# A change to a kernel

A Trainium2 kernel in raw Bass. Each change is traced through the code before it is run; then its result is given, and at the end why.

## The inputs

From the reference program:

~~~python
kernel_name = 'mk_gnn_preln_d2_gnn_r32_069f83'
~~~

The reference program's inputs, by name, type and shape:

~~~text
x: float32 [3125, 256]
src: int32 [50000]
dst: int32 [50000]
edge_type_16: int32 [50000]
edge_weight1: float32 [50000, 1]
L0_gnn_W_pool: float32 [256, 256]
L0_gnn_b_pool: float32 [256]
L0_gnn_W_self: float32 [256, 256]
L0_gnn_b_self: float32 [256]
L0_gnn_W_neigh: float32 [256, 256]
L0_gnn_b_neigh: float32 [256]
L1_gnn_task_embedding: float32 [256]
L1_gnn_edge_emb: float32 [16, 256]
L1_gnn_msg_W: float32 [256, 256]
L1_gnn_msg_b: float32 [256]
L1_gnn_att_W1: float32 [1024, 256]
L1_gnn_att_b1: float32 [256]
L1_gnn_att_W2: float32 [256, 1]
L1_gnn_att_b2: float32 [1]
L1_gnn_edge_scale: float32 []
L1_gnn_ma_W1: float32 [256, 512]
L1_gnn_ma_b1: float32 [512]
L1_gnn_ma_W2: float32 [512, 512]
L1_gnn_ma_b2: float32 [512]
L1_gnn_up_W1: float32 [512, 256]
L1_gnn_up_b1: float32 [256]
L1_gnn_up_W2: float32 [256, 256]
L1_gnn_up_b2: float32 [256]
L1_gnn_ua_W1: float32 [256, 512]
L1_gnn_ua_b1: float32 [512]
L1_gnn_ua_W2: float32 [512, 512]
L1_gnn_ua_b2: float32 [512]
L1_gnn_ln_g: float32 [256]
L1_gnn_ln_b: float32 [256]
~~~

## The kernel

This version passes the check below. Parts that the changes do not touch are left out, as marked.

~~~python
import concourse.bass as bass
from concourse import mybir
from contextlib import ExitStack
from itertools import count
def gnn_two_layers(nc, A, out):
    fp32, bf16, i32 = mybir.dt.float32, mybir.dt.bfloat16, mybir.dt.int32
    ALU, ACT, AX = mybir.AluOpType, mybir.ActivationFunctionType, mybir.AxisListType
    P = 128
    N, D = A["x"].shape
    E = A["src"].shape[0]
    TY = A["L1_gnn_edge_emb"].shape[0]
    WIN = P - TY
    NT = -(-N // WIN)
    LAST = N - (NT - 1) * WIN
    GN = 4
    NG = NT // GN
# ... lines 17 to 23 left out
    SG = 4
# ... lines 25 to 61 left out
    with top:
        def sbt(name, shape, dt, ctx=top):
            return ctx.enter_context(nc.sbuf_tensor(name, shape, dt))
        ps = top.enter_context(nc.psum_tensor("ps", [P, 8 * 512], fp32))
# ... lines 66 to 86 left out
        def bank(b, n=1):
            return ps[:, b * 512:(b + n) * 512]
# ... lines 89 to 108 left out
        with b1:
# ... lines 110 to 113 left out
            def sem(name):
                first_sems.append(nc.alloc_semaphore(name))
                return first_sems[-1]
# ... lines 117 to 174 left out
            def _(eng):
# ... lines 176 to 190 left out
                for i in range(NG):
                    for n, (k0, k1) in enumerate(halves_of(i)):
                        eng.wait_ge(hpo_ready, i + n + 1)
                        rows = slice((i * GN + k0) * WIN, (i * GN + k1) * WIN)
# ... lines 195 to 200 left out
            def _(eng):
# ... lines 202 to 207 left out
                eng.activation(wpT[:, :], bank(7), ACT.Copy).then_inc(wT_ready, 1)
# ... lines 209 to 212 left out
                for i in range(NG + 2):
# ... lines 214 to 221 left out
                    if 1 <= i <= NG:
# ... lines 223 to 226 left out
                        eng.activation(hT[(i - 1) % 2][:, :].rearrange("p (k c) -> p k c", k=GN), src, ACT.Copy).then_inc(hT_ready, 1)
# ... lines 228 to 278 left out
            def _(eng):
# ... lines 280 to 305 left out
                def scales(i):
                    g = slice(i * GN, (i + 1) * GN)
# ... lines 308 to 330 left out
        def has(g):
            return 0 <= g < NGR
        def wait(eng, sem, n):
            if n > 0:
                eng.wait_ge(sem, n)
# ... lines 336 to 339 left out
        def windows(eng, g):
            n = next(load_no)
            regs = [eng.alloc_register(name=f"win{n}_{k}") for k in range(SG)]
# ... lines 343 to 362 left out
        with b2:
# ... lines 364 to 607 left out
            def _(eng):
# ... lines 609 to 620 left out
                for n, w in enumerate((wsT, wn)):
                    eng.wait_ge(wT_ps, n + 1)
                    eng.activation(w[:, :], bank(n), ACT.Copy).then_inc(wT_ready, 1)
                eng.wait_ge(wT_ready, 2)
                for j in range(CH):
# ... lines 626 to 630 left out
                    eng.activation(weighted_at(j), row_at(j), ACT.Copy, scale=chain_w[:, j:j + 1]).then_inc(gw_ready, 1)
                    i = at(j, X_PUT, XS, NG)
                    if i is not None:
# ... lines 634 to 637 left out
                        eng.activation(hT[i % 2][:, :].rearrange("p (k c) -> p k c", k=GN), src, ACT.Copy).then_inc(hT_ready, 1)
# ... lines 639 to 645 left out
                eng.activation(carry, bank(5)[:, 0:D], ACT.Copy).then_inc(carried, 1)
# ... lines 647 to 786 left out
            def _(eng):
# ... lines 788 to 828 left out
                def split_nodes(part):
                    if part == 0:
                        after(eng.tensor_scalar(quo[:, :], own[:, :], 1.0 / WIN, 0.5 / WIN - 0.5, ALU.mult, ALU.add))
                        after(eng.tensor_copy(part_i[:, :], quo[:, :]))
                    if part == 1:
# ... lines 834 to 836 left out
                    if part == 2:
                        after(eng.tensor_scalar(off[:, :], low[:, :], 0.0, None, ALU.is_lt))
                        after(eng.tensor_tensor(quo[:, :], quo[:, :], off[:, :], ALU.subtract))
                    if part == 3:
                        after(eng.tensor_scalar(off[:, :], low[:, :], float(WIN), None, ALU.is_ge))
                        after(eng.tensor_tensor(quo[:, :], quo[:, :], off[:, :], ALU.add))
                    if part == 4:
# ... lines 844 to 858 left out
                def slots(part):
                    if part == 0:
# ... lines 861 to 864 left out
                    if part == 1:
                        after(eng.tensor_tensor(nsl[:, :], s_f[:, 1:NT + 1], s_f[:, 0:NT], ALU.subtract))
# ... lines 867 to 870 left out
                    if part == 2:
# ... lines 872 to 878 left out
                    if part == 3:
# ... lines 880 to 885 left out
                        after(eng.tensor_tensor(cp[:, :], jf[:, :], cp[:, :], ALU.subtract))
# ... lines 887 to 889 left out
                def batch(q):
# ... lines 891 to 895 left out
                    jj = slice(q * BJ, q * BJ + n)
# ... lines 897 to 900 left out
                def weights(part):
                    if part == 0:
# ... lines 903 to 908 left out
                    if part == 1:
# ... lines 910 to 921 left out
                    if part == 2:
# ... lines 923 to 927 left out
                        after(eng.tensor_tensor(rres, rsb, rpart[:, 0:D], ALU.subtract))
                    if part == 3:
                        after(eng.tensor_copy(rpart[:, D:2 * D], rres))
                        after(eng.tensor_tensor(rres2, rres, rpart[:, D:2 * D], ALU.subtract))
                        after(eng.tensor_copy(rpart[:, 2 * D:3 * D], rres2))
                    if part == 4:
# ... lines 934 to 936 left out
                    if part == 5:
                        eng.wait_ge(tps, 5)
                        eng.tensor_copy(em[:, :], bank(5)[0:TY, 0:D]).then_inc(em_taken, 1)
                def tie():
                    first = slice(0, 1)
# ... lines 942 to 950 left out
                def ends(part):
                    if part == 0:
                        eng.wait_ge(hot_used, NBJ)
                        eng.tensor_copy(cnt_n[:, :], bank(2)[0:WIN, 0:NT]).then_inc(cnt_taken, 1)
                    if part == 1:
# ... lines 956 to 961 left out
                        after(eng.tensor_tensor(end_f[:, :], end_f[:, :], end_t[:, :], ALU.subtract))
                        after(eng.tensor_tensor(end_f[:, :], bank(0)[0:WIN, 0:NT], end_f[:, :], ALU.add))
                    if part == 2:
# ... lines 965 to 969 left out
                        late = slice(GN, NT)
                        after(eng.scalar_tensor_tensor(out=end_t[:, late], in0=bank(0)[0:WIN, 2 * NT + GN:3 * NT], scalar=float(P * CH),
                                                       in1=end_f[:, late], op0=ALU.add, op1=ALU.subtract))
# ... lines 973 to 1017 left out
                    o = hf * (P + 1)
                    eng.tensor_tensor_scan(run[:, o + 1:o + P + 1], link[:, :], bank(4)[:, hf * P:(hf + 1) * P], -NEG,
                                           ALU.add, ALU.max).then_inc(ran, 1)
                eng.wait_ge(tied_ready, GN)
            for old in first_sems:
                nc.release_semaphore(old)
        chains.close()
        qw = sbt("qw", [P, NT * 3 * D], bf16)
        qw3 = qw[:, :].rearrange("p (w c) -> p w c", w=NT)
        lng = sbt("lng", [WIN, D], fp32)
        power = sbt("power", [WIN, 8], fp32)
        b34 = ExitStack()
        with b34:
            def s(name, shape, dt):
                return sbt(name, shape, dt, b34)
            def sem(name):
                return b34.enter_context(nc.semaphore(name))
            RING = 6
            LAG = 3
            KG = 2
            gbuf = s("gbuf", [P, (RING - 1) * SG * SW], fp32)
            gath = [gbuf[:, r * SG * SW:(r + 1) * SG * SW] for r in range(RING - 1)] + [attw[:, :]]
            pm = [gbuf[:, r * GN * 2 * D:(r + 1) * GN * 2 * D] for r in range(2)]
            h, hb, ngb = ([gbuf[0:WIN, (4 + 2 * n + r) * GN * D:(5 + 2 * n + r) * GN * D] for r in range(2)] for n in range(3))
            placed = s("placed", [P, 3 * SG * WIN], fp32)
            place = [placed[:, r * SG * WIN:(r + 1) * SG * WIN] for r in range(3)]
            qr = placed[0:WIN, 0:GN * D]
            qr3 = qr.rearrange("p (k d) -> p k d", k=GN)
            key = [wn[:, :].bitcast(bf16), s("key", [P, KG * GW], bf16)[:, :]]
            hot = [halves[:, 0:GW], halves[:, GW:2 * GW]]
            logit = [s(f"logit{r}", [P, SG], fp32) for r in range(3)]
            onec = cols[:, 0:1]
            ramp = bank(7)[:, AW:AW + P]
            pnum = bank(7)[:, AW + P:AW + P + 1]
            upb2, lnb, st, mv, ve, rs, nb = (acc[0:WIN, a:b] for a, b in zip(SMALL[:-2], SMALL[1:-1]))
            st3 = st.rearrange("p (t c) -> p t c", t=NT)
            mv3 = mv.rearrange("p (t c) -> p t c", t=NT)
            chosen = sem("chosen")
            mended = sem("mended")
            mend_out = sem("mend_out")
            merged = sem("merged")
            n_turned = sem("n_turned")
            n_put = sem("n_put")
            types_in = sem("types_in")
            consts_in = sem("consts_in")
            n_ready = sem("n_ready")
            x1_ready = sem("x1_ready")
            bn = sem("bn_b")
            power_set = sem("power_set")
            var_ready = sem("var_ready_b")
            rs_ready = sem("rs_ready_b")
            nb_ready = sem("nb_ready_b")
            h_ready = sem("h_ready_b")
            hb_ready = sem("hb_ready")
            hb_out = [sem(f"hb_out{r}") for r in range(2)]
            t_ready = sem("t_ready_b")
            hT_ready = sem("hT_ready_b")
            pm_ready = sem("pm_ready")
# ... lines 1076 to 1086 stand in the diff
            one_set = sem("one_set")
            ramp_set = sem("ramp_set")
            got = [sem(f"got1_{r}") for r in range(RING)]
            key_in = [sem(f"key_in{r}") for r in range(2)]
            hot_ready = sem("hot_ready")
            z_ready = sem("z_ready")
            p_added = sem("p_added")
            gelu_ready = sem("gelu_ready")
            logit_ready = sem("logit_ready")
            delta_ready = sem("delta_ready")
            ew_ready = sem("ew_ready")
            match_ready = sem("match_ready")
            place_ready = sem("place_ready")
            sums_ready = sem("sums_ready")
            summed = sem("summed1")
            u_ready = sem("u_ready4")
            u_out = sem("u_out4")
            em_in = sem("em_in")
            acc3 = acc[:, 0:NT * AW].rearrange("p (w c) -> p w c", c=AW)
            block = b34.enter_context(nc.Block())
            U0, US = 6, 7
            assert U0 + US * (NT // 2 - 1) + 1 < NGR
            def pair_of(g):
                return (g - U0) // US if g >= U0 and (g - U0) % US == 0 and (g - U0) // US < NT // 2 else None
            def nodes(n0, n1, half):
                return up[:, half * NT * WIN + n0:half * NT * WIN + n1]
            def pair_cols(p, half):
                return nodes(p * 2 * WIN, (p + 1) * 2 * WIN, half).rearrange("p (k n) -> p k n", k=2)
            NM = NT * WIN
            def tiles_of(i):
                first, last = i * GN * WIN // P, (i + 1) * GN * WIN // P
                return range(first, last if i < NG - 1 else -(-NM // P))
            def nodes_in(m):
                return min(P, NM - m * P)
            def by_act(i):
                return sum((len(tiles_of(n)) + 1) // 2 for n in range(i))
            def by_vec(i):
                return sum(len(tiles_of(n)) // 2 for n in range(i))
            def slots_in(g):
                return min(SG, USED - g * SG)
            def p_by_vector(g, k):
                return slots_in(g) == SG and k == SG - 1
            def gath3(r):
                return gath[r].rearrange("p (k c) -> p k c", k=SG)
            def node_rows_of(i):
                return first_rows(i) if i < 2 else ngb[i % 2]
            QE = 1
            qf = qw[:, QE * GN * (3 * D):].bitcast(fp32)
            o_row = GW * FLD
            nat = qf[0:NGR, 0:o_row]
# ... lines 1137 to 1142 stand in the diff
                return t.rearrange("p (k d) -> p k d", k=GN)
            def pm_parts(i):
                return [(0, len(tiles_of(i)))] if i < NG - 1 else [(0, 2), (2, 3), (3, 4)]
            assert len(tiles_of(NG - 1)) == GN and max(len(tiles_of(i)) for i in range(NG)) <= GN
            def put_all(eng):
                for r in range(2):
                    eng.wait_ge(hb_out[r], 16 * len(range(r, NG, 2)))
                    eng.wait_ge(pm_out[r], 16 * sum(len(pm_parts(i)) for i in range(r, NG, 2)))
            @block.sync
            def _(eng):
                eng.wait_ge(mended, 1)
                eng.dma_start(hist_d[P * CH + 1:P * CH + 1 + P, :], mend).then_inc(mend_out, 16)
                eng.wait_ge(ngot[1], 16 * GN)
                eng.dma_start(upb2, prow(A["L1_gnn_up_b2"], WIN)).then_inc(consts_in, 16)
                eng.dma_start(lnb, prow(A["L1_gnn_ln_b"], WIN)).then_inc(consts_in, 16)
                eng.dma_start(lng[:, :], prow(A["L1_gnn_ln_g"], WIN)).then_inc(consts_in, 16)
                for i in range(NG):
                    rows = slice(i * GN * WIN, (i + 1) * GN * WIN)
                    eng.wait_ge(hb_ready, i + 1)
                    eng.dma_start(hb_d[rows, :].rearrange("(k p) d -> p k d", p=WIN), rows_by_k(hb[i % 2])).then_inc(hb_out[i % 2], 16)
                    for k0, k1 in pm_parts(i):
                        eng.wait_ge(pm_a, by_act(i) + (k1 + 1) // 2)
                        eng.wait_ge(pm_v, by_vec(i) + k1 // 2)
                        m0, m1 = tiles_of(i)[k0], tiles_of(i)[k1 - 1] + 1
                        n = nodes_in(m1 - 1)
                        eng.dma_start(pm_d[m0 * P:(m1 - 1) * P + n, :].rearrange("(k p) d -> p k d", p=n),
                                      rows_by_k(pm[i % 2])[0:n, k0:k1, :]).then_inc(pm_out[i % 2], 16)
                    if i == REC_AT:
                        eng.wait_ge(nat_in, 16 * SG)
                        eng.dma_start(qw3[WIN:P, :, :], bc(rpart, NT)).then_inc(types_in, 16)
                    if i == FLD_AT:
                        eng.wait_ge(rows_ready, 2)
                        for d, t in ((node_row_d, row_n), (type_row_d, row_t)):
                            for g0, g1 in ((0, EVEN), (EVEN, NGR)):
                                eng.dma_start(d.rearrange("(g e) -> g e", g=NGR)[g0:g1, :], t[g0:g1, :]).then_inc(rows_out, 16)
                eng.wait_ge(rows_out, 64)
                eng.wait_ge(n_ready, NG)
                eng.dma_start(acc3[WIN:P, :, 0:D], bc(em[:, :], NT)).then_inc(em_in, 16)
                for n, g in enumerate(range(0, NGR, KG)):
                    if n >= 2:
                        eng.wait_ge(hot_ready, g - KG)
                    cols_n = (min(g + KG, NGR) - g) * GW
                    key_r = key[n % 2][:, 0:cols_n]
                    eng.dma_start(key_r[0:WIN, :], prow(node_row_d[g * GW:g * GW + cols_n], WIN)).then_inc(key_in[n % 2], 16)
                    eng.dma_start(key_r[WIN:P, :], prow(type_row_d[g * GW:g * GW + cols_n], TY)).then_inc(key_in[n % 2], 16)
                eng.wait_ge(types_in, 16)
                eng.wait_ge(em_in, 16)
                eng.wait_ge(consts_in, 48)
                put_all(eng)
            @block.gpsimd
            def _(eng):
                def root(i):
                    g = slice(i * GN, (i + 1) * GN)
                    eng.wait_ge(var_ready, i + 1)
                    eng.tensor_tensor(rs[:, g], ve[:, g], power[:, 0:GN], ALU.pow).then_inc(rs_ready, 1)
                eng.memset(power[:, :], -0.5).then_inc(power_set, 1)
                eng.wait_ge(power_set, 1)
                eng.wait_ge(fld_out, 16)
                eng.wait_ge(want_ready, 1)
                eng.wait_ge(want_in, 16)
                for k in range(SG):
                    eng.indirect_dma_start(nat[:, k * P * FLD:(k + 1) * P * FLD], None, slots_d,
                                           bass.IndirectOffsetOnAxis(ap=want[0:NGR, k:k + 1], axis=0)).then_inc(nat_in, 16)
                eng.wait_ge(mend_out, 16)
                node_rows(eng, 1, first_rows(1))
                for i in range(NG):
                    if i + 2 < NG:
                        if i >= 2:
                            eng.wait_ge(n_turned, i + 1)
                        node_rows(eng, i + 2, ngb[i % 2])
                    root(i)
                eng.wait_ge(n_ready, NG)
                eng.wait_ge(hb_ready, NG)
                eng.wait_ge(x_biased, NG)
                eng.memset(acc[0:WIN, :], 0.0).then_inc(acc_zero, 1)
                eng.wait_ge(n_turned, NG)
                eng.wait_ge(t_ready, NG)
                put_all(eng)
# ... lines 1221 to 1227 stand in the diff
                        eng.indirect_dma_start(gath3(g % RING)[:, k, 0:2 * D], None, pm_d[:, :],
                                               bass.IndirectOffsetOnAxis(ap=srcs[:, g * SG + k:g * SG + k + 1], axis=0))\
                           .then_inc(got[g % RING], 16)
            @block.tensor
            def _(eng):
                def choose():
                    for k in range(GN):
                        t = k
                        ins = eng.matmul(bank(0, 2)[0:WIN, k * D:(k + 1) * D], tied[:, t * WIN:(t + 1) * WIN], carry, start=True, stop=True)
                    ins.then_inc(chosen, 1)
                def turn_n(i):
                    if i == 0:
                        eng.wait_ge(merged, 1)
                    else:
# ... lines 1242 to 1248 stand in the diff
                                                node_rows_of(i)[:, k * D + hf * P:k * D + hf * P + P], ident[0:WIN, 0:WIN])
                    ins.then_inc(n_turned, 1)
                def neigh(i):
                    eng.wait_ge(n_put, i + 1)
                    if i >= 1:
                        eng.wait_ge(x1_ready, i)
                    for k in range(GN):
                        for hf in range(2):
                            at = (i * GN + k) * ACW0 + hf * WIN
                            ins = eng.matmul(bank(0, 2)[0:WIN, k * D:(k + 1) * D], acc[:, at:at + WIN],
                                             wn[:, hf * D:(hf + 1) * D], start=hf == 0, stop=hf == 1)
                    ins.then_inc(n_ready, 1)
                def turn_h(i):
                    eng.wait_ge(h_ready, i + 1)
                    if i >= 1:
                        eng.wait_ge(pm_a, by_act(i - 1) + 1)
                        eng.wait_ge(pm_v, by_vec(i - 1) + 1)
                    for k in range(GN):
                        for hf in range(2):
                            ins = eng.transpose(bank(4, 2)[:, k * 256 + hf * WIN:k * 256 + (hf + 1) * WIN],
                                                h[i % 2][:, k * D + hf * P:k * D + hf * P + P], ident[0:WIN, 0:WIN])
                    ins.then_inc(t_ready, 1)
                def messages(i):
                    eng.wait_ge(hT_ready, i + 1)
                    for k, m in enumerate(tiles_of(i)):
                        if i >= 1 and k == 2:
                            eng.wait_ge(pm_a, by_act(i))
                        if i >= 1 and k == 3:
                            eng.wait_ge(pm_v, by_vec(i))
                        n = nodes_in(m)
                        for half, w in enumerate((attw[:, 0:2 * D], mc[:, :])):
                            for hf in range(2):
                                ins = eng.matmul(bank(4 + k)[0:n, half * D:(half + 1) * D], nodes(m * P, m * P + n, hf),
                                                 w[:, hf * D:(hf + 1) * D], start=hf == 0, stop=hf == 1)
# ... lines 1283 to 1298 stand in the diff
                    eng.wait_ge(flds_ready, 1)
                    for f, b in enumerate((2, 3, 0)):
                        for k in range(SG):
                            ins = eng.transpose(bank(b)[:, k * NGR:(k + 1) * NGR],
                                                nat3[:, k * P:(k + 1) * P, f], ident[0:NGR, 0:NGR])
                        ins.then_inc(cols_ready, 1)
                def keep_warm(n, b=6):
                    for _ in range(n):
                        eng.matmul(bank(b)[:, 0:P], ident[:, :], ident[:, :], start=True, stop=True)
                choose()
                keep_warm(12)
                turn_n(0)
                neigh(0)
                keep_warm(10)
                turn_n(1)
                neigh(1)
                for i in range(NG):
                    if i == COL_AT:
                        turn_fields()
                    turn_h(i)
                    if i + 2 < NG:
                        turn_n(i + 2)
                    messages(i)
                    if i + 2 < NG:
                        neigh(i + 2)
                    if 1 <= i <= QE:
                        keys_q(i - 1)
# ... lines 1326 to 1332 stand in the diff
                    if has(g):
                        w = windows(eng, g)
                        wait(eng, logit_ready, g - 1)
                        if pair_of(g - 1) is not None:
                            eng.wait_ge(u_out, pair_of(g - 1) + 1)
                        eng.wait_ge(hot_ready, g + 1)
                        eng.wait_ge(got[r], n * (16 * SG) + 16 * slots_in(g))
                        for k in range(slots_in(g)):
                            to = bank(2 * (g % 2), 2)[:, k * D:(k + 1) * D]
                            for part in range(3):
                                ins = eng.matmul(to, hot[g % 2][:, k * P:(k + 1) * P],
                                           qw[:, bass.ds(w[k] * (3 * D) + part * D, D)], start=part == 0,
                                           stop=part == 2 and p_by_vector(g, k))
                            if not p_by_vector(g, k):
                                ins = eng.matmul(to, ident[:, :], gath3(r)[:, k, 0:D], start=False, stop=True)
                            if k == slots_in(g) - 1:
                                ins.then_inc(z_ready, 2 - k // 2)
                            elif k % 2 == 1:
                                ins.then_inc(z_ready, 1)
                    p = pair_of(g)
                    if p is not None:
                        eng.wait_ge(logit_ready, g)
                        for f in range(2):
                            to = bank(2 * ((g + 1) % 2))[:, f * ACW0:(f + 1) * ACW0]
                            for hf in range(2):
                                ins = eng.matmul(to, upw1[:, hf * D + f * P:hf * D + (f + 1) * P],
                                                 pair_cols(p, hf), start=hf == 0, stop=hf == 1)
                        ins.then_inc(u_ready, 1)
                    if has(g - 2):
                        q = (g - 2) % RING
                        eng.wait_ge(place_ready, g - 1)
                        for k in range(slots_in(g - 2)):
                            wait(eng, summed, (g - 3) * SG + k + 1)
                            if k == SG - 1:
                                eng.wait_ge(match_ready, min(g + 1, NGR))
                                eng.wait_ge(hot_ready, min(g + 2, NGR))
                            eng.matmul(bank(4 + k)[0:WIN, 0:AW], place[q % 3][:, k * WIN:(k + 1) * WIN],
                                       gath3(q)[:, k, D:SW], start=True, stop=True).then_inc(sums_ready, 1)
                over_groups(edge_step, RING, 2)
                eng.wait_ge(logit_ready, NGR - 1)
                keep_warm(8, 2 * ((NGR - 2) % 2))
            @block.scalar
            def _(eng):
                def put_n(i):
                    eng.wait_ge(n_turned, i + 1)
                    eng.activation(acc[:, i * GN * ACW0:(i + 1) * GN * ACW0].rearrange("p (k c) -> p k c", k=GN),
                                   bank(2, 2).rearrange("p (k c) -> p k c", k=GN)[:, :, 0:ACW0], ACT.Copy).then_inc(n_put, 1)
                def rows_h(i):
                    if i >= 2:
                        eng.wait_ge(t_ready, i - 1)
                        eng.wait_ge(hb_ready, i - 1)
                    eng.wait_ge(nb_ready, i + 1)
                    for k in range(GN):
                        t = i * GN + k
                        ins = eng.activation(h[i % 2][:, k * D:(k + 1) * D], x[:, t * D:(t + 1) * D], ACT.Relu,
                                             scale=rs[:, t:t + 1], bias=nb[:, t:t + 1])
                    ins.then_inc(h_ready, 1)
                def take(i, k):
                    if k == 0 and i >= 2:
                        eng.wait_ge(pm_out[i % 2], 16 * (i // 2))
                    m = tiles_of(i)[k]
# ... lines 1394 to 1405 stand in the diff
                for i in range(NG):
# ... lines 1407 to 1426 stand in the diff
                        for half in range(2):
                            eng.wait_ge(z_ready, g * 2 + half + 1)
                            if half == 1 and slots_in(g) == SG:
                                eng.wait_ge(p_added, g + 1)
                            zb = bank(2 * (g % 2) + half)
                            eng.activation(zb, zb, ACT.Gelu).then_inc(gelu_ready, 1)
                    p = pair_of(g)
                    if p is not None:
                        eng.wait_ge(u_ready, p + 1)
                        for f in range(2):
                            from_f = bank(2 * ((g + 1) % 2))[:, f * ACW0:(f + 1) * ACW0]
                            ins = eng.activation(pair_cols(p, f), from_f.rearrange("p (k n) -> p k n", k=2),
                                                 ACT.Identity, bias=c2[:, f:f + 1])
                        ins.then_inc(u_out, 1)
                    if has(g - 1):
                        q = (g - 1) % 3
                        eng.wait_ge(logit_ready, g)
                        eng.activation(logit[q][:, :], logit[q][:, :], ACT.Tanh, bias=b2c[:, :]).then_inc(delta_ready, 1)
                        eng.wait_ge(delta_ready, g)
                        eng.activation(logit[q][:, :], logit[q][:, :], ACT.Identity, scale=esc[:, :], bias=onec).then_inc(ew_ready, 1)
                        eng.wait_ge(ew_ready, g)
                        eng.wait_ge(match_ready, g)
                        for k in range(slots_in(g - 1)):
                            at = place[q][:, k * WIN:(k + 1) * WIN]
                            ins = eng.activation(at, at, ACT.Copy, scale=logit[q][:, k:k + 1])
                        ins.then_inc(place_ready, 1)
                over_groups(edge_step, RING, 1)
            @block.vector
            def _(eng):
                eng.memset(onec, 1.0).then_inc(one_set, 1)
                def merge():
                    eng.wait_ge(ngot[0], 16 * GN)
                    eng.wait_ge(chosen, 1)
                    for k in range(GN):
                        nk = node_rows_of(0)[:, k * D:(k + 1) * D]
                        ins = eng.scalar_tensor_tensor(out=nk, in0=bank(0, 2)[0:WIN, k * D:(k + 1) * D],
                                                       scalar=keep[:, k:k + 1], in1=nk, op0=ALU.add, op1=ALU.max)
                    ins.then_inc(merged, 1)
                def mend_rows():
                    eng.wait_ge(mend_in, 16)
                    eng.tensor_tensor(mend, mend, carry, ALU.max).then_inc(mended, 1)
                def rows_x(i):
                    eng.wait_ge(n_ready, i + 1)
                    xg = x[:, i * GN * D:(i + 1) * GN * D]
                    eng.tensor_tensor(xg, bank(0, 2)[0:WIN, :], xg, ALU.add).then_inc(x1_ready, 1)
                    eng.wait_ge(x1_ready, i + 1)
                    for t in range(i * GN, (i + 1) * GN):
                        ins = eng.bn_stats(st3[:, t, :], x[:, t * D:(t + 1) * D])
                    ins.then_inc(bn, 1)
                    eng.wait_ge(bn, 2 * i + 1)
                    for t in range(i * GN, (i + 1) * GN):
                        ins = eng.bn_aggr(mv3[:, t, :], st3[:, t, :])
                    ins.then_inc(bn, 1)
                    eng.wait_ge(bn, 2 * i + 2)
                    g = slice(i * GN, (i + 1) * GN)
                    eng.tensor_scalar(ve[:, g], mv3[:, g, 1], 1e-5, None, ALU.add).then_inc(var_ready, 1)
                def shifts(i):
                    g = slice(i * GN, (i + 1) * GN)
                    eng.wait_ge(rs_ready, i + 1)
                    eng.scalar_tensor_tensor(out=nb[:, g], in0=mv3[:, g, 0], scalar=-1.0, in1=rs[:, g],
                                             op0=ALU.mult, op1=ALU.mult).then_inc(nb_ready, 1)
                def take(i, k):
                    if k == 1 and i >= 2:
                        eng.wait_ge(pm_out[i % 2], 16 * (i // 2))
                    if k >= len(tiles_of(i)):
                        return
                    m = tiles_of(i)[k]
                    n = nodes_in(m)
                    eng.wait_ge(pm_ready, m + 1)
                    eng.tensor_copy(pm[i % 2][0:n, k * 2 * D:(k + 1) * 2 * D], bank(4 + k)[0:n, :]).then_inc(pm_v, 1)
                def biases(i):
                    if i == 0:
                        eng.wait_ge(consts_in, 48)
                    if i >= 2:
                        eng.wait_ge(hb_out[i % 2], 16 * (i // 2))
                    eng.wait_ge(h_ready, i + 1)
                    eng.tensor_tensor(rows_by_k(hb[i % 2]), rows_by_k(h[i % 2]), bc(upb2, GN), ALU.add).then_inc(hb_ready, 1)
                    xg = x3[:, i * GN:(i + 1) * GN, :]
                    eng.tensor_tensor(xg, xg, bc(lnb, GN), ALU.add).then_inc(x_biased, 1)
                def slot_fields():
                    e1 = nat3[:, :, 1]
                    e1k = e1.rearrange("p (k e) -> p k e", k=SG)
                    eng.wait_ge(nat_in, 16 * SG)
                    eng.wait_ge(w0_ready, 1)
                    eng.tensor_tensor(e1k, e1k, bi(w0, P), ALU.subtract).then_inc(fld_step, 1)
                    eng.wait_ge(fld_step, 1)
                    eng.tensor_copy(row_n, e1).then_inc(flds_ready, 1)
                    eng.tensor_copy(row_t, nat3[:, :, 2]).then_inc(rows_ready, 2)
                def take_fields():
                    for f, b in enumerate((2, 3, 0)):
                        eng.wait_ge(cols_ready, f + 1)
# ... lines 1518 to 1531 stand in the diff
                shifts(0)
                for i in range(NG):
                    if i == COL_AT:
                        take_fields()
                    eng.wait_ge(t_ready, i + 1)
                    for hf in range(2):
                        ins = eng.tensor_copy(nodes(i * GN * WIN, (i + 1) * GN * WIN, hf).rearrange("p (k n) -> p k n", k=GN),
                                              bank(4, 2).rearrange("p (k c) -> p k c", k=GN)[:, :, hf * WIN:(hf + 1) * WIN])
                    ins.then_inc(hT_ready, 1)
# ... lines 1541 to 1554 stand in the diff
                    n, at = g // KG, g % KG * GW
                    eng.wait_ge(key_in[n % 2], (n // 2 + 1) * 32)
                    eng.tensor_tensor(hot[g % 2], key[n % 2][:, at:at + GW], pnum.to_broadcast([P, GW]), ALU.is_equal).then_inc(hot_ready, 1)
                eng.wait_ge(pm_v, by_vec(NG))
                eng.wait_ge(pm_a, by_act(NG))
# ... lines 1560 to 1589 stand in the diff
                        eng.tensor_tensor(zk, zk, gath3(r)[:, SG - 1, 0:D], ALU.add).then_inc(p_added, 1)
                    if has(g):
                        for k in range(slots_in(g)):
                            if k % 2 == 0:
                                eng.wait_ge(gelu_ready, g * 2 + k // 2 + 1)
                            zk = bank(2 * (g % 2), 2)[:, k * D:(k + 1) * D]
                            ins = eng.tensor_tensor_reduce(gath3(r)[:, k, 0:D], zk, w2b[:, :], 1.0, 0.0, ALU.mult, ALU.add, logit[r % 3][:, k:k + 1])
                        ins.then_inc(logit_ready, 1)
                over_groups(edge_step, RING, LAG)
        b5 = ExitStack()
        with b5:
            def s(name, shape, dt):
                return sbt(name, shape, dt, b5)
            def s2(name, shape, dt, n=2):
                return [sbt(f"{name}{r}", shape, dt, b5) for r in range(n)]
            def sem(name):
                return b5.enter_context(nc.semaphore(name))
            GW4 = GN * WIN
            deg = s("deg", [WIN, NT], fp32)
            rd = s("rd", [WIN, NT], fp32)
            dg = s2("dg", [P, GW4], fp32)
            HI = P - 32
            u = s2("u", [P, 2 * GW4], fp32)
            hb = qw[0:WIN, 0:2 * NT * D].bitcast(fp32)
            y = s2("y_c", [WIN, GN * D], fp32, 3)
            st = s("st_c", [WIN, NT * 6], fp32)
            mv = s("mv_c", [WIN, NT * 2], fp32)
            ve = s("ve_c", [WIN, NT], fp32)
            rs = s("rs_c", [WIN, NT], fp32)
            nb = s("nb_c", [WIN, NT], fp32)
            st3 = st[:, :].rearrange("p (t c) -> p t c", t=NT)
            mv3 = mv[:, :].rearrange("p (t c) -> p t c", t=NT)
            hb_in = [sem(f"hb_in{i}") for i in range(NG)]
            rd_ready = sem("rd_ready")
            dg_ready = sem("dg_ready")
            scaled = sem("scaled")
            tt_ps = sem("tt_ps")
            tt_out = sem("tt_out")
            u_ps = sem("u_ps")
            u_ready = sem("u_ready")
            ge_ready = sem("ge_ready")
            y_ps = sem("y_ps")
            y_ready = sem("y_ready")
            bn = sem("bn_c")
            var_ready = sem("var_ready_c")
            rs_ready = sem("rs_ready_c")
            nb_ready = sem("nb_ready_c")
            yn_ready = sem("yn_ready")
            gained = sem("gained")
            out_ready = sem("out_ready")
            stored = sem("stored")
            block = b5.enter_context(nc.Block())
            def group(t, i):
                return t[:, i * GN * D:(i + 1) * GN * D]
            parts = [[(0, GN)]] * (NG - 1) + [[(0, GN // 2), (GN // 2, GN)]]
            @block.sync
            def _(eng):
                for i in range(NG):
# ... lines 1648 to 1664 left out
            def _(eng):
                for i in range(NG):
                    g = slice(i * GN, (i + 1) * GN)
# ... lines 1668 to 1717 left out
            def _(eng):
                def diagonal(i):
                    eng.wait_ge(tt_out, i + 1)
                    for k in range(GN):
                        t = i * GN + k
                        ins = eng.activation(dg[i % 2][0:WIN, k * WIN:(k + 1) * WIN], ident[0:WIN, 0:WIN], ACT.Copy, scale=rd[:, t:t + 1])
                    ins.then_inc(dg_ready, 1)
                def take_types(i):
# ... lines 1726 to 1728 left out
                    eng.activation(dg[i % 2][HI:P, :], bank(i % 2)[HI:P, 0:GW4], ACT.Copy).then_inc(tt_out, 1)
# ... lines 1730 to 1751 left out
            def _(eng):
# ... lines 1753 to 1769 left out
                def rows_y(i):
# ... lines 1771 to 1785 left out
                    g = slice(i * GN, (i + 1) * GN)
                    eng.tensor_scalar(ve[:, g], mv3[:, g, 1], 1e-5, None, ALU.add).then_inc(var_ready, 1)
                def shifts(i):
                    g = slice(i * GN, (i + 1) * GN)
# ... lines 1790 to 1831 left out
~~~

## The check

Each version is built for the chip and then run in the instruction-level simulator with its race detector on. The run must end, and the outputs must be finite and agree with the reference within bounds. A version can fail by a data race, a semaphore race, a deadlock, NaN or inf, wrong values, a read of memory that it has not written, or a refusal by the build. The simulator fills memory that was never written with NaN and refuses most reads of bytes that still belong to an earlier tile.

## Change 1, to the kernel above

~~~diff
--- before.py
+++ after.py
@@ -1076,11 +1076,11 @@
             pm_a = sem("pm_a")
             pm_v = sem("pm_v")
             pm_out = [sem(f"pm_out{r}") for r in range(2)]
-            q_ready = sem("q_ready")
-            q_hi = sem("q_hi")
-            q_res = sem("q_res")
-            q_mid = sem("q_mid")
-            q_low = sem("q_low")
+            q_ready = sem("q_ready_h")
+            q_hi = sem("q_hi_h")
+            q_res = sem("q_res_h")
+            q_mid = sem("q_mid_h")
+            q_low = sem("q_low_h")
             x_biased = sem("x_biased")
             acc_zero = sem("acc_zero")
             fld_step = sem("fld_step")
@@ -1137,6 +1137,12 @@
             nat3 = nat.rearrange("p (e f) -> p e f", f=FLD)
             row_n, row_t = (qf[0:NGR, c:c + GW // 2].bitcast(bf16) for c in (o_row, o_row + GW // 2))
             REC_AT, FLD_AT, COL_AT = 2, 4, NG - 1
+            def q_pair(u):
+                return rows_by_k(bank((2 if u // 2 < QE else 2 * (u // 2 % 2)) + u % 2)[0:WIN, :])
+            def q_part(u, part):
+                return qw3[0:WIN, 2 * u:2 * u + 2, part * D:(part + 1) * D]
+            def q_left(u):
+                return qr3[:, 2 * (u % 2):2 * (u % 2) + 2, :]
             def q_bank(i):
                 return bank(2, 2) if i < QE else bank(2 * (i % 2), 2)
             def rows_by_k(t):
@@ -1221,7 +1227,7 @@
                 eng.wait_ge(cols_taken, FLD)
                 for g in range(NGR):
                     if g == RING - 1:
-                        eng.wait_ge(q_ready, NG)
+                        eng.wait_ge(q_ready, 2 * NG)
                     if g >= RING:
                         eng.wait_ge(sums_ready, (g - RING + 1) * SG)
                     for k in range(slots_in(g)):
@@ -1242,7 +1248,7 @@
                         eng.wait_ge(ngot[i % 4], (i // 4 + 1) * (16 * GN))
                         eng.wait_ge(n_put, i)
                     if 4 <= i < QE + 4:
-                        eng.wait_ge(q_res, i - 3)
+                        eng.wait_ge(q_res, 2 * (i - 3))
                     for k in range(GN):
                         for hf in range(2):
                             ins = eng.transpose(bank(2, 2)[:, k * 256 + hf * WIN:k * 256 + (hf + 1) * WIN],
@@ -1283,16 +1289,17 @@
                         ins.then_inc(pm_ready, 1)
                 def keys_q(i):
                     if i >= 2:
-                        eng.wait_ge(q_res, i - 1)
+                        eng.wait_ge(q_res, 2 * (i - 1))
                     if i < QE:
                         eng.wait_ge(n_put, min(NG, i + 4))
-                        wait(eng, q_res, i)
+                        wait(eng, q_res, 2 * i)
                     for k in range(GN):
                         at = (i * GN + k) * WIN
                         for hf in range(2):
                             ins = eng.matmul(q_bank(i)[0:WIN, k * D:(k + 1) * D], nodes(at, at + WIN, hf),
                                              attw[:, (2 + hf) * D:(3 + hf) * D], start=hf == 0, stop=hf == 1)
-                    ins.then_inc(q_ready, 1)
+                        if k % 2 == 1:
+                            ins.then_inc(q_ready, 1)
                 def turn_fields():
                     eng.wait_ge(n_put, NG)
                     eng.wait_ge(x1_ready, NG)
@@ -1326,7 +1333,7 @@
                 eng.wait_ge(cols_taken, FLD)
                 for i in range(QE, NG):
                     keys_q(i)
-                eng.wait_ge(q_low, NG)
+                eng.wait_ge(q_low, 2 * NG)
                 eng.wait_ge(pm_a, by_act(NG))
                 eng.wait_ge(pm_v, by_vec(NG))
                 def edge_step(g, r, n):
@@ -1394,12 +1401,12 @@
                     n = nodes_in(m)
                     eng.wait_ge(pm_ready, m + 1)
                     eng.activation(pm[i % 2][0:n, k * 2 * D:(k + 1) * 2 * D], bank(4 + k)[0:n, :], ACT.Copy).then_inc(pm_a, 1)
-                def q_high(i):
-                    eng.wait_ge(q_ready, i + 1)
-                    eng.activation(qw3[0:WIN, i * GN:(i + 1) * GN, 0:D], rows_by_k(q_bank(i)[0:WIN, :]), ACT.Copy).then_inc(q_hi, 1)
-                def q_middle(i):
-                    eng.wait_ge(q_res, i + 1)
-                    eng.activation(qw3[0:WIN, i * GN:(i + 1) * GN, D:2 * D], qr3, ACT.Copy).then_inc(q_mid, 1)
+                def q_high(u):
+                    eng.wait_ge(q_ready, u + 1)
+                    eng.activation(q_part(u, 0), q_pair(u), ACT.Copy).then_inc(q_hi, 1)
+                def q_middle(u):
+                    eng.wait_ge(q_res, u + 1)
+                    eng.activation(q_part(u, 1), q_left(u), ACT.Copy).then_inc(q_mid, 1)
                 put_n(0)
                 put_n(1)
                 rows_h(0)
@@ -1407,20 +1414,22 @@
                     if i + 2 < NG:
                         put_n(i + 2)
                     if 2 <= i <= QE + 1:
-                        q_middle(i - 2)
+                        q_middle(2 * (i - 2))
+                        q_middle(2 * (i - 2) + 1)
                     take(i, 0)
                     if i + 1 < NG:
                         rows_h(i + 1)
                     take(i, 2)
                     if 1 <= i <= QE:
-                        q_high(i - 1)
+                        q_high(2 * (i - 1))
+                        q_high(2 * (i - 1) + 1)
                 eng.wait_ge(cols_ready, FLD)
                 eng.wait_ge(rows_out, 64)
-                for i in range(QE, NG + 1):
-                    if i < NG:
-                        q_high(i)
-                    if i > QE:
-                        q_middle(i - 1)
+                for u in range(2 * QE, 2 * NG + 1):
+                    if u < 2 * NG:
+                        q_high(u)
+                    if u > 2 * QE:
+                        q_middle(u - 1)
                 eng.wait_ge(one_set, 1)
                 def edge_step(g, r, n):
                     if has(g):
@@ -1518,14 +1527,13 @@
                         src = bank(b)[:, 0:SG * NGR].rearrange("p (k g) -> p g k", k=SG)
                         to = srcs[:, :].rearrange("p (g k) -> p g k", k=SG) if f == 0 else edgef4[:, :, {2: 0, 1: 1}[f], :]
                         eng.tensor_copy(to, src).then_inc(cols_taken, 1)
-                def q_residue(i):
-                    wait(eng, q_low, i)
-                    eng.wait_ge(q_hi, i + 1)
-                    eng.tensor_tensor(qr3, rows_by_k(q_bank(i)[0:WIN, :]), qw3[0:WIN, i * GN:(i + 1) * GN, 0:D], ALU.subtract).then_inc(q_res, 1)
-                def q_lowest(i):
-                    eng.wait_ge(q_mid, i + 1)
-                    win = slice(i * GN, (i + 1) * GN)
-                    eng.tensor_tensor(qw3[0:WIN, win, 2 * D:3 * D], qr3, qw3[0:WIN, win, D:2 * D], ALU.subtract).then_inc(q_low, 1)
+                def q_residue(u):
+                    wait(eng, q_low, u - 1)
+                    eng.wait_ge(q_hi, u + 1)
+                    eng.tensor_tensor(q_left(u), q_pair(u), q_part(u, 0), ALU.subtract).then_inc(q_res, 1)
+                def q_lowest(u):
+                    eng.wait_ge(q_mid, u + 1)
+                    eng.tensor_tensor(q_part(u, 2), q_left(u), q_part(u, 1), ALU.subtract).then_inc(q_low, 1)
                 merge()
                 mend_rows()
                 rows_x(0)
@@ -1541,14 +1549,16 @@
                     if i + 1 < NG:
                         rows_x(i + 1)
                     if 2 <= i <= QE + 1:
-                        q_lowest(i - 2)
+                        q_lowest(2 * (i - 2))
+                        q_lowest(2 * (i - 2) + 1)
                     take(i, 1)
                     if i + 1 < NG:
                         shifts(i + 1)
                     biases(i)
                     take(i, 3)
                     if 1 <= i <= QE:
-                        q_residue(i - 1)
+                        q_residue(2 * (i - 1))
+                        q_residue(2 * (i - 1) + 1)
                     if i == FLD_AT - 1:
                         slot_fields()
                 def match_keys(g):
@@ -1560,30 +1570,41 @@
                 eng.tensor_copy(ramp, iof[:, :]).then_inc(ramp_set, 1)
                 eng.tensor_copy(pnum, pcol[:, 0:1]).then_inc(ramp_set, 1)
                 eng.wait_ge(ramp_set, 2)
-                for i in range(QE, NG):
-                    q_residue(i)
-                    if i == NG - 1:
+                for u in range(2 * QE, 2 * NG + 1):
+                    if u < 2 * NG:
+                        q_residue(u)
+                    if u == 2 * NG - 1:
                         match_keys(0)
-                    q_lowest(i)
-                eng.wait_ge(q_low, NG)
+                    if u > 2 * QE:
+                        q_lowest(u - 1)
+                eng.wait_ge(q_low, 2 * NG)
                 eng.wait_ge(types_in, 16)
                 eng.wait_ge(acc_zero, 1)
                 put_all(eng)
                 def edge_step(g, r, n):
-                    if has(g - LAG):
+                    here = slots_in(g - LAG) if has(g - LAG) else 0
+                    if here:
                         w = windows(eng, g - LAG)
-                        for k in range(slots_in(g - LAG)):
+                    def add_sum(k):
+                        if k < here:
                             to = acc[0:WIN, bass.ds(w[k] * AW, AW)]
                             eng.wait_ge(sums_ready, (g - LAG) * SG + k + 1)
                             wait(eng, summed, (g - LAG) * SG + k)
                             eng.tensor_tensor(to, bank(4 + k)[0:WIN, 0:AW], to, ALU.add).then_inc(summed, 1)
+                    add_sum(0)
                     if has(g):
                         e0 = g * (2 * SG)
+                        if here:
+                            eng.wait_ge(sums_ready, (g - LAG) * SG + here)
                         eng.tensor_tensor(gath3(r)[:, :, 2 * D:SW], bc(ramp[:, 0:TY], SG), bi(edgef[:, e0:e0 + SG], TY), ALU.is_equal)
+                    add_sum(1)
+                    if has(g):
                         eng.tensor_tensor(place[r % 3][:, :].rearrange("p (k t) -> p k t", k=SG), bc(ramp[:, 0:WIN], SG),
                                           bi(edgef[:, e0 + SG:e0 + 2 * SG], WIN), ALU.is_equal).then_inc(match_ready, 1)
+                    add_sum(2)
                     if has(g + 1):
                         match_keys(g + 1)
+                    add_sum(3)
                     if has(g) and slots_in(g) == SG:
                         eng.wait_ge(z_ready, g * 2 + 2)
                         zk = bank(2 * (g % 2), 2)[:, (SG - 1) * D:SG * D]
~~~

### Trace

1. The hunks, in order.
- The five `q_*` semaphores get new names.
- `q_pair(u)`, `q_part(u, part)` and `q_left(u)` are added over the PSUM banks, `qw3` and `qr3`.
- The gpsimd wait on `q_ready` becomes `2 * NG`.
- `turn_n` and `keys_q` wait on doubled `q_res` counts, and `keys_q` increments `q_ready` after k = 1 and k = 3.
- The tensor wait on `q_low` is doubled.
- `q_high`, `q_middle`, `q_residue` and `q_lowest` work on half groups u, and their loops run to `2 * NG`.
- The vector `edge_step` spreads the four sums of group g-LAG between the matches, with a new wait on `sums_ready`.

2. Names and counts. The Python variables keep their names, so every user sees the renamed semaphores. `keys_q` gives 2 increments per group, hence 2·NG in total. `q_res`, `q_hi`, `q_mid` and `q_low` get one per u, hence 2·NG each. The waits `2 * NG` on gpsimd, tensor and vector agree.

3. Banks. `bank(0, 2)[0:WIN, k * D:(k + 1) * D]` for GN = 4 spans 1024 columns, so D = 256. Columns k = 0, 1 fill the first bank and k = 2, 3 the second. For u = 0, 1 `q_pair` takes banks 2, 3; for u = 2, 3 it takes 2·(1 % 2) + u % 2 = 2, 3; for u = 4, 5 banks 0, 1. This agrees with `q_bank`. Can PE write a bank that ACT reads? After k = 1 PE goes on to the second bank while ACT reads the first, and the Trainium skill's PSUM page makes different banks safe. Closed.

4. Bank reuse. Group 2 waits `q_res` ≥ 2, the residues of u = 0, 1; group 3 waits 4, those of u = 2, 3. Group 1 shares banks 2, 3 with group 0, and `turn_n(4)` has already waited `q_res` ≥ 2 on the same queue. Each residue waits `q_hi`, so the ACT read ended as well. Closed.

5. The two halves of `qr`. Residue(u) waits `q_low` ≥ u-1, which means lowest(u-2) has finished. Lowest(u-2) itself waited `q_mid` ≥ u-1, so ACT had also read that half.
- First trips: u = 0, 1 wait for nothing.
- u = 2 needs `q_low` 1, given at loop i = 2.
- Middle: u = 5 needs `q_low` 4, and lowest(3) is issued in trip u = 4.
- Last: u = 2·NG runs only lowest(2·NG-1), and ACT has run middle(2·NG-1) in its own last trip.

There is no cycle: ACT issues high(u) before middle(u-1), and DVE issues residue(u) before lowest(u-1). Closed.

6. Shapes of the new operands. `q_pair` calls `rows_by_k(bank(...)[0:WIN, :])`. The only printed body is `return t.rearrange("p (k d) -> p k d", k=GN)`; it stands after `def rows_by_k(t):` in the kernel and is unchanged. The argument has 512 columns, so with k = 4 the inner size is 128, and `q_pair(u)` is [WIN, 4, 128]. `q_part(u, part)` is `qw3[0:WIN, 2 * u:2 * u + 2, part * D:(part + 1) * D]`, which is [WIN, 2, 256]. `q_left(u)` is `qr3[:, 2 * (u % 2):2 * (u % 2) + 2, :]`, also [WIN, 2, 256]. The old `q_bank` operand had 1024 columns, for which k = GN gave [WIN, 4, 256], equal to its partners.

7. Where the shapes meet. `eng.activation(q_part(u, 0), q_pair(u), ACT.Copy)` has an output of 2 × 256 and an input of 4 × 128. `eng.tensor_tensor(q_left(u), q_pair(u), q_part(u, 0), ALU.subtract)` has in0 of 4 × 128 against in1 and output of 2 × 256. Could it be harmless? Each has 512 elements per partition, and read as a flat stream they pair correctly, since 4 × 128 is contiguous. An engine that only walks streams would give the right values. Elementwise operands of unlike shape, however, neither equal nor broadcast to each other: 4 against 2 and 128 against 256. The Trainium skill does not say whether the builder compares shapes or only counts. The first meeting comes at u = 0, while the program is built. This stays open as a refusal.

8. `edge_step`, first trips. For g = 0, 1, 2 `here` is 0, `add_sum` does nothing, and the matches run as before. At g = 3 `add_sum(0)` waits `sums_ready` ≥ 1 and adds from bank 4; then the new wait asks for 4. PE's k = 3 sum of group 0, in tensor step 2, needs `match_ready` ≥ 3 and `hot_ready` ≥ 4. Vector steps 0 to 2 and `match_keys(3)` give both before step 3. No deadlock.

9. Bank 7 holds `ramp` and `pnum`, and PE writes its k = 3 sum there. Can a match at g = 10 read `ramp` during that write? The wait for (7)·SG + 4 sums stands before the first match, so group 7's write has ended. Group 8's write, in tensor step 10, waits `match_ready` ≥ 11, `hot_ready` ≥ 12 and `summed` ≥ 32, which covers both matches, `match_keys(11)` and `add_sum(3)` of group 7. Closed.

10. `place[g % 3]` was read by group g-3's sums, which the same wait covers. `hot[(g + 1) % 2]` was read by z(g-1), which PE issued before sums of g-3; matmuls complete in program order, so the wait covers it. For g < LAG, step g-1 has waited for `gelu_ready`, which follows z(g-1). Each accumulator add waits `summed` of the add before it, so the read after write on `acc` is ordered.

11. The last trips. At g = NGR, NGR+1 and NGR+2 no match runs, and `add_sum` stops at `here` for a short last group. `w` and `e0` are used only under the conditions that set them. Closed.

12. `place` overlies `qr`, and `qw` beyond QE overlies `nat`. The vector `eng.wait_ge(q_low, 2 * NG)` precedes the first place write, and the ACT `eng.wait_ge(rows_out, 64)` precedes the first `q_part` write beyond unit 1. Closed.

13. Weighing. Synchronisation, banks and reuse all close. What remains is step 7: `rows_by_k` still splits by GN while half a group has two windows, so an elementwise instruction gets operands of 4 × 128 and 2 × 256. If shapes are compared, the refusal comes first, on every schedule. If only element counts matter, the values come out right and the version passes. The forecast is a refusal by the build, with real room for a pass.

Verdict before the run: the build refuses it (chance of passing: 40 in 100).

### Result

The version passed the check.

## Why change 1 passed

A near version failed with a data race:

~~~text
PsumBankConflict: PSUM bank conflict (core 0): DVE READ(ps) and the earlier PE WRITE(ps) both use PSUM bank 7, partitions 0-31, and nothing orders them: the earlier instruction is PE instruction #1184 and engine DVE is only synchronized with PE instructions through #1181.
Prior Instruction I-7479 :  PE Matmult wait:S[hot_ready]>=4 out=[dt.float32@ps_set+3584:[[4096, 112], [1, 272]]] in=[dt.float32@gbuf_set+1840:[[10560, 128], [1, 272]], dt.float32@placed_set+336:[[1344, 128], [1, 112]]] start_tensor_calc=True stop_tensor_calc=True tile_size=(128, 128) tile_position=(0, 0)  update:S[sums_ready]++1
[cut]
~~~

From that version to this one:

~~~diff
--- before.py
+++ after.py
@@ -1595,9 +1595,9 @@
                     if has(g):
                         e0 = g * (2 * SG)
+                        if here:
+                            eng.wait_ge(sums_ready, (g - LAG) * SG + here)
                         eng.tensor_tensor(gath3(r)[:, :, 2 * D:SW], bc(ramp[:, 0:TY], SG), bi(edgef[:, e0:e0 + SG], TY), ALU.is_equal)
                     add_sum(1)
                     if has(g):
-                        if here:
-                            eng.wait_ge(sums_ready, (g - LAG) * SG + here)
                         eng.tensor_tensor(place[r % 3][:, :].rearrange("p (k t) -> p k t", k=SG), bc(ramp[:, 0:WIN], SG),
                                           bi(edgef[:, e0 + SG:e0 + 2 * SG], WIN), ALU.is_equal).then_inc(match_ready, 1)
~~~

The riskiest place is PSUM bank 7. `ramp` and `pnum` live there (`ramp = bank(7)[:, AW:AW + P]`), and PE writes the k = 3 sum into `bank(4 + k)`, the same bank. Once the four sums are spread between the matches, the first match, which reads `ramp[:, 0:TY]`, runs after `add_sum(0)` only, which has waited for just the first sum of group g-LAG.

The rule comes from the message and the PSUM page: two engines that use the same bank and 32-partition quadrant must be ordered, whichever columns they touch.

The passing version puts `eng.wait_ge(sums_ready, (g - LAG) * SG + here)` ahead of that match. At g = 3 this is `sums_ready` ≥ 4, so group 0's k = 3 matmul has completed. The next such write, for group 1, waits on `match_ready` ≥ 4 and `hot_ready` ≥ 5, so it follows both matches and `match_keys(4)`.

The near version had the wait only before the second match. Its message shows a DVE read of bank 7 against a PE matmul waiting on `hot_ready` ≥ 4, which is group 0's k = 3 sum. DVE was synchronized through #1181 and the matmul is #1184, three later: k = 0 against k = 3. The DVE instruction is not named, but the first match at g = 3 is the only read of bank 7 that stands ahead of that version's wait and behind it in the passing one, since `add_sum(1)` reads bank 5. Before the change, all four sums were waited for before either match.

On a chip. No chip run of this version is shown, and a pass in the simulator leaves that open.

The trace in hindsight. Step 7 went wrong. It took operands of 4 × 128 and 2 × 256 in `eng.tensor_tensor(q_left(u), q_pair(u), q_part(u, 0), ALU.subtract)` as grounds for a refusal, assuming without support that the builder demands equal shapes. The step itself counted 512 elements on each side in the same order. `eng.activation(zb, zb, ACT.Gelu)` and `rows_x`, which pairs `bank(0, 2)[0:WIN, :]` with `xg`, both flat, use operands of like shape, so neither line settles the rule. The step-13 forecast should have remained on the traced facts: the stream pairs correctly. The run shows the build accepts it.

Step 9 was right and met the near version's very fault: it named the wait before the first match as the line that closes bank 7. Step 13 should have ranked that as the riskiest access. These counts hold: `q_low` ≥ u-1, `2 * NG` totals, and `summed` ≥ 32 at g = 10.

To carry over. When a block of PSUM accumulations is spread between other reads on the same engine, check that every read of a constant kept in one of those banks still follows a wait for the last matmul into that bank, even at disjoint columns. Operands of unlike view but equal element count and order are not by themselves grounds to forecast a refusal.
